# A change to a kernel

A Trainium2 kernel in raw Bass. Each change is traced through the code before it is run; then its result is given, and at the end why.

## The inputs

From the reference program:

~~~python
kernel_name = 'mk_gnn_ffn_d1_gnn_r16_9a5b85'
~~~

The reference program's inputs, by name, type and shape:

~~~text
x: float32 [3125, 256]
src: int32 [103125]
dst: int32 [103125]
L0_gnn_W_in: float32 [256, 256]
L0_gnn_b_in: float32 [256]
L0_gnn_W_out: float32 [256, 256]
L0_gnn_b_out: float32 [256]
L0_ffn_gamma: float32 [256]
L0_ffn_beta: float32 [256]
L0_ffn_Wr: float32 [256, 8]
L0_ffn_br: float32 [8]
L0_ffn_W1: float32 [8, 256, 512]
L0_ffn_b1: float32 [8, 512]
L0_ffn_W2: float32 [8, 512, 256]
L0_ffn_b2: float32 [8, 256]
~~~

## The kernel

This version passes the check below. Parts that the changes do not touch are left out, as marked.

~~~python
from contextlib import ExitStack
import concourse.bass as bass
from concourse import mybir
F32 = mybir.dt.float32
F16 = mybir.dt.float16
I32 = mybir.dt.int32
I16 = mybir.dt.int16
ALU = mybir.AluOpType
ACT = mybir.ActivationFunctionType
AX = mybir.AxisListType
ROUND = 1.5 * 2.0**23
def gnn_ffn(nc, x, src, dst, edges, W_inT, b_in, W_outT, b_out, gamma, beta, Wr, br, W1, b1, W2, b2, out):
    N, D = x.shape
    E = src.shape[0]
    NP = 125
    T = N // NP
    DK = D // 128
    WIN = 5
    NR = T // WIN
    Q = WIN * T
    SL = 2
    SLOTS = SL * NP
    GRAN = 25
    ROWS = (E - SLOTS) // GRAN + 1
    COARSE = E // GRAN // NP
    STEPS = 6
    PAIRS = [(t, min(2, T - t)) for t in range(0, T, 2)]
    NPAIR = len(PAIRS)
    C = WIN * SL
    NB = T // WIN
    EARLY = T - WIN
    EC = E // NP
    assert N < 2**15 and EC % GRAN == 0
    assert N == NP * T and E % (GRAN * NP) == 0 and (E - SLOTS) % GRAN == 0
    NE, _, H = W1.shape
    HK = H // 128
    TOP = 2
    WP = H // 128
    WH = DK * H // 2
    assert DK * H == WP * D and STEPS - 2 == NE // 2 and WP <= WIN - 1 and NE // 2 < WIN and 2 * WH == HK * D
    FT = (TOP * N + NE * 127) // 128
    CB = 10
    assert T * TOP % CB == 0
    FU = 8
    FR = 4
    EARLY_AT = 2
    XR = 4
    LAG = 3
    HX = 25
    HX_EVERY = 2
    assert N % HX == 0 and T + 1 + HX * HX_EVERY <= 3 * T + 1
    assert FT % FU == 0
    EU = 5
    PARTS = ((0, (T + 1) // 2), ((T + 1) // 2, T // 2))
# ... lines 55 to 63 stand in the diff
    h_dram = nc.dram_tensor("h_dram", (N, D), F32, kind="Internal").ap()
    hx_dram = nc.dram_tensor("hx_dram", (N, D), F32, kind="Internal").ap()
    w16_dram = nc.dram_tensor("w16_dram", (NE * 2 * 128, 2 * WP * D), F16, kind="Internal").ap()
    w16_v = w16_dram.rearrange("(e l k) (n w) -> e l k n w", e=NE, l=2, n=2)
    x_v = x.rearrange("(p t) f -> p t f", t=T)
    h_v = h_dram.rearrange("(p t) f -> p t f", t=T)
    hx_v = hx_dram.rearrange("(p t) f -> p t f", t=T)
    early_v = early_dram.rearrange("(p t) f -> p t f", t=T)
    term_v = term_dram.rearrange("(p t) f -> p t f", t=T)
    with ExitStack() as ctx:
        def sb(name, shape, dt):
            return ctx.enter_context(nc.sbuf_tensor(name, shape, dt))
        def sem(name):
            return ctx.enter_context(nc.semaphore(name))
        ADJ = T * T * NP
        REG = 3126
        adj = sb("adj", [128, T * REG], F16)
        v_a = sb("v_a", [128, T * 2 * D], F16)
        v_b = sb("v_b", [128, T * 2 * D], F16)
        ps = ctx.enter_context(nc.psum_tensor("ps", [128, 8, 512], F32))
        def over(buf, at, n, dt, parts=128):
            size = 4 if dt in (F32, I32) else 2
            assert at % size == 0
            v = buf[0:parts, at // 2:at // 2 + n * size // 2]
            return v if dt == F16 else v.bitcast(dt)
        def of_tile(flat, i, u, at, n):
            dt, size = flat.dtype, 2 if flat.dtype == F16 else 4
            tiles = flat.bitcast(mybir.dt.uint8).rearrange("p (i u b) -> p i u b", i=T // WIN, u=WIN)
            group = bass.ds(i, 1) if not isinstance(i, int) else slice(i, i + 1)
            return tiles[:, group, u, at * size:(at + n) * size].rearrange("p a b -> p (a b)").bitcast(dt)
        adj_w = adj[0:NP, 0:ADJ].rearrange("b (r q p) -> b r q p", r=NR, q=Q)
        va = v_a[0:NP, :].rearrange("p (t f) -> p t f", t=T)
        vb = v_b[0:NP, :].rearrange("p (t f) -> p t f", t=T)
        cinv = sb("cinv", [128, STEPS, T], F32)
        h_ring = sb("h_ring", [128, 2, D], F32)
        t_hi = sb("t_hi", [128, D], F32)
        w_hi16 = sb("w_hi16", [128, WH], F16)
        w_max = sb("w_max", [128, 2 * NE * 2], F32)
        w_top = sb("w_top", [128, 2 * NE], F32)[:, :]
        w_all = sb("w_all", [128, 2 * NE], F32)[:, :]
        sw = sb("sw", [128, 2 * NE], F32)[:, :]
        iw = sb("iw", [128, 2 * NE], F32)[:, :]
        scale = sb("scale", [128, 2], F32)
        in_windows = sb("in_windows", [128, 1], F32)
        ones_col = sb("ones_col", [128, 1], F32)
        covered = sb("covered", [1, 1], I32)
        at = (T - WIN) * T * NP * 2
        x_flat = over(adj, at, T * D, F32, NP)
        x_all = x_flat.rearrange("p (t f) -> p t f", t=T)
        at = 0
        def take(n, dt, parts=128):
            nonlocal at
            v = over(adj, at, n, dt, parts)
            at += (n * (4 if dt in (F32, I32) else 2) + 3) // 4 * 4
# ... lines 118 to 123 left out
        above = take(COARSE * N // WIN, F16, NP).rearrange("p (j g) -> p j g", j=COARSE)
# ... lines 125 to 134 left out
        iota_g = take(N // WIN, F16)
# ... lines 136 to 138 left out
        count_row = take(N // WIN, F32)
# ... lines 140 to 168 left out
        def take_b(n, dt):
            nonlocal at
            v = over(v_b, at, n, dt, NP)
# ... lines 172 to 176 left out
        v_early = [take_b(2 * D, F16) for _ in range(3)]
        assert at <= T * 2 * D * 2
        x1 = adj[0:NP, :].bitcast(F32).rearrange("p (t r) -> p t r", t=T)[:, :, 0:D]
        XW = 2 * D
        EW = DK * H
        assert EW == HK * D and XW + 2 * EW + 2 * D <= REG
        ex8 = adj[:, :].bitcast(mybir.dt.uint8).rearrange("p (t r) -> p t r", t=T)
        ex16 = adj[:, :].rearrange("p (t r) -> p t r", t=T)
        ex32 = adj[:, :].bitcast(F32).rearrange("p (t r) -> p t r", t=T)
        PARTS_W = ((0, 2), (1, 3))
        ex8_of = [adj[:, part * REG:T * REG].bitcast(mybir.dt.uint8).rearrange("p (t r) -> p t r", t=T - part) for part in PARTS_W[0]]
        def w_block(part, layer, low, at, n):
            at = 2 * (XW + low * EW + at)
            return ex8_of[layer][:, bass.ds(part, 1), at:at + 2 * n].rearrange("p a w -> p (a w)").bitcast(F16)
        def w_both(part):
            return ex16[:, part, XW:XW + 2 * EW].rearrange("p a w -> p (a w)")
        def w_spare(buf):
            at = EARLY * 2 * D * 2
            raw = [over(buf, at + k * WH * 4, WH, F32) for k in range(2)]
            return raw, over(buf, at + 2 * WH * 4, WH, F16)
        assert 2 * WH * 4 + WH * 2 <= WIN * 2 * D * 2
        def b2_part(part):
            at = XW // 2 + EW
            return ex32[:, part, at:at + D].rearrange("p a w -> p (a w)")
        def taker(buf):
            used = [0]
            def take(n, dt, parts=128):
                v = over(buf, used[0], n, dt, parts)
                used[0] += (n * (4 if dt in (F32, I32) else 2) + 3) // 4 * 4
                assert used[0] <= (T * REG * 2 if buf is adj else T * 2 * D * 2), used
                return v
            return take
        fa = taker(v_a)
        ident2 = fa(128, F32)
        ident16 = fa(128, F16)
        ones2 = fa(128, F32)
        ga_bc, be_bc = fa(D, F32), fa(D, F32)
        wr_sb = fa(DK * NE, F32).rearrange("k (b e) -> k b e", b=DK)
        br_bc = fa(NE, F32)
        lg = fa(T * NE, F32, NP).rearrange("p (t e) -> p t e", t=T)
        stats2 = fa(6, F32, NP)
        mv_t = fa(2, F32, NP)
        mv2 = fa(2 * T, F32, NP).rearrange("p (t s) -> p t s", s=2)
        ve2, sd2, rt2 = (fa(WIN, F32, NP) for _ in range(3))
        ve3, sd3, rt3 = (fa(1, F32, NP) for _ in range(3))
        rr = fa(T, F32, NP)
        gb_max = fa(2, F32)
        gb_sq = fa(2, F32)
        xn_sq = fa(2, F32)
        xs_scale = fa(2, F32)
        pow_i = fa(NE, I32)
        pow_j = fa(NE, I32)
        sh, ih, g1, g2 = (fa(NE, F32) for _ in range(4))
        b1T = fa(NE * HK, F32)
# ... lines 231 to 237 stand in the diff
        low_scatters = fa(1, I32, 1)
        exp_of, part_of = (over(adj, ((T - 1) * REG + XW) * 2 + 4 * D * FR + n * 4 * FT, FT, I32)
                                      for n in range(2))
        xn2 = [fa(D, F32, NP) for _ in range(WIN)]
        xnT = [fa(DK * NP, F32).rearrange("k (b p) -> k b p", b=DK) for _ in range(2)]
        xs_f = fa(WIN * 2 * D, F16)
        xs_r = [xs_f[0:NP, j * 2 * D:(j + 1) * 2 * D] for j in range(WIN)]
        fb = taker(v_b)
        oh_pos = fb(T * TOP * 128, F16, NP).rearrange("p (n x c) -> p n x c", x=128, c=CB)
        oh1, oh2, tmp1, tmp2, both, sum_a, sum_b, pos = (fb(T * NE, F32, NP).rearrange("p (t e) -> p t e", t=T) for _ in range(8))
        per_p = fb(NE, F32, NP)
        totals, tiles_a, tiles_b, tiles_c = (fb(NE, F32) for _ in range(4))
        slot_base = fb(NE, F32, NP)
        s_top, s_all, s_tile, s_pin = (fb(T * TOP, F32, NP) for _ in range(4))
        swap, w_a, w_b = (fb(T, F32, NP) for _ in range(3))
        low_top = fb(1, F32, NP)
        low_end = fb(1, F32, 1)
        tok_p, tok_b, dest, empty, expert = (fb(FT, F32) for _ in range(5))
        le_tiles = fb(FT * NE, F32).rearrange("p (j e) -> p j e", e=NE)
        assert XW + 128 * CB <= REG and NE // 2 * 5 < T - 1
        iota_xc = over(adj, ((T - 2) * REG + XW) * 2, 128 * CB, F16, NP).rearrange("p (x c) -> p x c", c=CB)
# ... lines 259 to 264 stand in the diff
        xT16 = [fc(2 * D, F16).rearrange("k (b s) -> k b s", b=2 * DK) for _ in range(XR)]
        h_g = [fc(H, F32) for _ in range(2)]
        h_hi = [fc(H, F16).rearrange("h (b s) -> h b s", b=HK) for _ in range(FR)]
        h_lo = [fc(H, F16).rearrange("h (b s) -> h b s", b=HK) for _ in range(FR)]
        at_y = ((T - 1) * REG + XW) * 2
        y_sb = [over(adj, at_y + r * D * 4, D, F32) for r in range(FR)]
        assert XW + 2 * WIN * D <= REG
        Y_PARTS = ((4, 9, 14, 19, 20), (0, 1, 2, 3, 5))
        y_in = [[over(adj, (Y_PARTS[k][i] * REG + XW) * 2, WIN * D, F32, NP).rearrange("p (t f) -> p t f", t=WIN) for k in range(TOP)]
                for i in range(NB)]
        fe = taker(adj)
        src_e, dst_i = fe(EC, I32, NP), fe(EC, I32, NP)
        dst_e = fe(EC, F32, NP)
        node = fe(N, F32, NP).rearrange("e (t p) -> e t p", t=T)
        oh_e = [fe(PARTS[0][1] * NP, F32, NP).rearrange("e (t p) -> e t p", p=NP) for _ in range(EU)]
        rows_e = [fe(D, F32, NP) for _ in range(EU)]
        src_col = [fe(1, I32, NP) for _ in range(EU)]
        ones_e, zeros_e = fe(1, F32, NP), fe(512, F32, 1)
        k_inv = fe(STEPS, F32, NP)
        deg_e = fe(T, F32, NP)
        term_e = fe(T * D, F32, NP).rearrange("p (t f) -> p t f", t=T)
        h_e = fe(T * D, F32, NP).rearrange("p (t f) -> p t f", t=T)
        names = """dst_in w_in_in iotas ident_ok above_ok count_sum count_row_ok count_ok start_ok deg_ok scale_ok
            early_back early_hi gathered keys_ok keyT_ps keyT_q stats_ok std_ok bound_ok ball_ok xn_ok xT_ps xT_ok h_ps
            silu_ok hw_ps hi_act h_act v_ready oh_ready win_ps win_out tile_ps hi_ok psum_read h_used f_const pool_const bo_mat
            ve_ok sd_ok z_ok xn2_ok xnT_ps xnT_ok lg_ps lg_ok xhi_ok xs_ok piece_used piece_hi w16_out
            b2_in w_in w_top_ok w_all_ok b1_top_ok b1_all_ok wsc_ok hx_ok ex_in ex_ok cnt_in cnt_ok rt_const rt_by_c rt_done tables_ok tok_ps idx_ok low_in low_ps low_ok
            pool_turn cover_sum cover_ps cover_ok term_ok e_const e_in e_col e_oh e_mm e_acc e_read e_term e_rows
            xg_T xgT_ok ffn_h gelu_ok hs_ok ffn_y y_ok y2_ok comb_ok""".split()
        S = {n: sem(n) for n in names}
        h_in = [sem(f"h_in{r}") for r in range(2)]
        h_out = [sem(f"h_out{r}") for r in range(3)]
        x_in = [sem(f"x_in{i}") for i in range(NB)]
        early_out = [sem(f"early_out{r}") for r in range(3)]
        xs_out = [sem(f"xs_out{r}") for r in range(WIN)]
        piece_in = [sem(f"piece_in{r}") for r in range(2)]
        g_in = [sem(f"g_in{r}") for r in range(FU)]
        y_out = [sem(f"y_out{r}") for r in range(FR)]
        yc_in = [[sem(f"y{k}_in{i}") for i in range(NB)] for k in range(TOP)]
        out_sem = sem("out_sem")
        e_gathered = [sem(f"e_gathered{r}") for r in range(EU)]
        block = ctx.enter_context(nc.Block())
        HALVES = (slice(0, 112), slice(112, NP))
        RB = [0, 1, 2, 0, 1]
        DIGITS_AT, KEYS_AT, FIRST_AT, DEGREES_AT = 3, 3, 5, 4
        ROOTS = ((0, 2 * WIN), (2 * WIN, T))
        PRIOR = [(2, 0), (2, 0), (1, 0), (2, 1), (2, 1)]
        LAST = (STEPS - 1) * T
        def ring(d, u):
            return RB[(u - d) % WIN]
        def uses(i, u, d):
            w = (u - d) % WIN
            group = i + (u - d - w) // WIN
            return PRIOR[w][0] * group + PRIOR[w][1]
        def need(eng, s, value):
            if not (isinstance(value, int) and value <= 0):
                eng.wait_ge(s, value)
        def loaded(table, most):
            def load(j, eng):
                _, values = nc.values_load_multi_w_load_instructions(
                    table[0:1, j:j + 1], engines=[eng.engine], min_val=0, max_val=most,
                    skip_runtime_bounds_check_because="a minimum with it made the table")
                return values[0]
            return load
        experts = loaded(exp_of, NE - 1)
        parts = loaded(part_of, T - 3)
        def has_unit(i, u):
            return u > 0 and (not isinstance(i, int) or 1 <= i <= NE // 2)
        def twin(u, d):
            return (u - d) % WIN % 2
        def earlier(m, u, d):
            return m - d - (0 if (u - d) % WIN == 0 else 1)
        def rows(flat, w):
            at = w if isinstance(w, int) else None
            return flat[:, slice(at, at + 1) if at is not None else bass.ds(w, 1), :].rearrange("p a f -> p (a f)")
        def w_half(s, i, u):
            e, half = bass.ds(2 * i + u // 2, 1), u % 2
            if s % 2 == 1:
                return W1[e, half * 128:half * 128 + 128, :].rearrange("a k h -> k (a h)"), "k (b h) -> k b h", 1
            return W2[e, half * 256:half * 256 + 256, :].rearrange("a (b h) d -> h (a b) d", h=128), "k (b h) -> k b h", 2
        def w16_half(s, i, u, low):
            e, half = bass.ds(2 * i + u // 2, 1), u % 2
            return w16_v[e, (s - 3):(s - 2), :, low, half * WH:(half + 1) * WH].rearrange("a b k w -> k (a b w)")
        def step_dest(s):
            return v_b if s % 2 == 0 else v_a
        H_OUT = [32 * len(range(slot, NPAIR, 3)) for slot in range(3)]
# ... lines 351 to 395 left out
        def _(sp):
# ... lines 397 to 454 left out
            sp.wait_ge(S["term_ok"], 1)
# ... lines 456 to 493 left out
            landed = sp.value_load(low_scatters, min_val=16, max_val=16 * (FT // FR))
            for r in range(FR):
                sp.wait_ge(y_out[r], landed)
            for i in range(NB):
                for part in HALVES:
                    sp.dma_start(y_in[i][0][part], y_v[0, part, i * WIN:(i + 1) * WIN, :]).then_inc(yc_in[0][i], 16)
# ... lines 500 to 505 left out
        def _(pool):
            g = nc.gpsimd
            g.iota(iota_g, [[1, N // WIN]], base=0, channel_multiplier=0, allow_small_or_imprecise_dtypes=True)
            g.iota(iota_row, [[1, 128]], base=0, channel_multiplier=0, allow_small_or_imprecise_dtypes=True)
            g.iota(iota_col, [[0, 1]], base=0, channel_multiplier=1, allow_small_or_imprecise_dtypes=True)
            g.memset(ones_col[:, :], 1.0)
            g.memset(ones16[:, :], 1.0).then_inc(S["iotas"], 1)
            g.iota(win_base, [[WIN, NR]], base=0, channel_multiplier=T, allow_small_or_imprecise_dtypes=True)
            g.iota(iota_x, [[1, 128], [0, SL]], base=0, channel_multiplier=0,
                   allow_small_or_imprecise_dtypes=True).then_inc(S["iotas"], 1)
# ... lines 516 to 518 left out
            for r in range(NR):
                g.indirect_dma_start(g_edges[:, r, :, :].rearrange("p s k -> p (s k)"), None, edge_rows,
                                     bass.IndirectOffsetOnAxis(ap=start_row[0:NP, r:r + 1], axis=0),
                                     ).then_inc(S["gathered"], 16)
            def sums(n, done):
                part = slice(n * N // HX, (n + 1) * N // HX)
                rows = N // HX
                g.dma_start(hx_dram[part, :], h_dram[part, :]).then_inc(S["hx_ok"], 16)
                pool.wait_ge(S["hx_ok"], done + 16)
                g.dma_start(hx_dram[part, :], x[part, :], max_dma_last_dim=8192, accum_op=ALU.add).then_inc(S["hx_ok"], 16)
                pool.wait_ge(S["hx_ok"], done + 32)
                g.dma_start(hx_dram[part, :], bass.AP(b_out.tensor, 0, [[0, rows], [1, D]]), accum_op=ALU.add).then_inc(S["hx_ok"], 16)
                pool.wait_ge(S["hx_ok"], done + 48)
            for slot in range(3):
                pool.wait_ge(h_out[slot], H_OUT[slot])
            for n in range(HX):
                pool.wait_ge(S["tile_ps"], T + 1 + n * HX_EVERY)
                sums(n, 48 * n)
            pool.wait_ge(S["w_top_ok"], 1)
            g.partition_all_reduce(w_all, w_top, 128, bass.bass_isa.ReduceOp.max).then_inc(S["w_all_ok"], 1)
            pool.wait_ge(S["cover_ok"], 1)
            fast = pool.value_load(covered[:, :], min_val=0, max_val=1)
            with pool.If(fast == 0):
                pool.wait_ge(S["v_ready"], T * STEPS)
                for slot in range(3):
                    pool.wait_ge(h_out[slot], H_OUT[slot])
                g.dma_start(src_e, src.rearrange("(p e) -> p e", p=NP)).then_inc(S["e_in"], 16)
                g.dma_start(dst_i, dst.rearrange("(p e) -> p e", p=NP)).then_inc(S["e_in"], 16)
                g.dma_start(h_e, h_v).then_inc(S["e_in"], 16)
                g.dma_start(term_v, h_v).then_inc(S["e_rows"], 16)
                g.iota(node, [[1, T], [T, NP]], base=0, channel_multiplier=0, allow_small_or_imprecise_dtypes=True)
                g.memset(ones_e, 1.0)
                for s in range(STEPS):
                    g.memset(k_inv[:, s:s + 1], 1.0 / (STEPS - s))
                g.memset(zeros_e, 0.0).then_inc(S["e_const"], 1)
                pool.wait_ge(S["e_in"], 48)
                with pool.Fori(0, STEPS) as s:
                    pool.wait_ge(S["e_rows"], s * 16 + 16)
                    pool.sem_inc(S["pool_turn"], 1)
                    for part in range(2):
                        with pool.Fori(0, EC // EU) as i:
                            for u in range(EU):
                                n = s * (2 * EC) + i * EU + (part * EC + u)
                                pool.wait_ge(S["e_mm"], n + 1)
                                pool.sem_inc(S["pool_turn"], 1)
                                g.tensor_copy(src_col[u], src_e[:, bass.ds(i * EU + u, 1)]).then_inc(S["e_col"], 1)
                                pool.wait_ge(S["e_col"], n + 1)
                                pool.sem_inc(S["pool_turn"], 1)
                                g.indirect_dma_start(rows_e[u], None, term_dram,
                                                     bass.IndirectOffsetOnAxis(ap=src_col[u], axis=0)).then_inc(e_gathered[u], 16)
                    pool.wait_ge(S["e_term"], s + 1)
                    pool.sem_inc(S["pool_turn"], 1)
                    g.dma_start(term_v, term_e).then_inc(S["e_rows"], 16)
                pool.wait_ge(S["e_rows"], 16 * (STEPS + 1))
                g.dma_start(h_v, term_e).then_inc(S["e_rows"], 16)
                pool.wait_ge(S["e_rows"], 16 * (STEPS + 2))
                for n in range(HX):
                    sums(n, 48 * (HX + n))
                pool.wait_ge(S["hx_ok"], 96 * HX)
            pool.wait_ge(S["term_ok"], 1)
            g.memset(ident2, 0.0)
            g.memset(ident16, 0.0)
            g.memset(ones2, 1.0)
# ... lines 582 to 587 stand in the diff
            g.affine_select(out=ident16, in_=ident16, compare_op=ALU.not_equal, fill=1.0, base=0, pattern=[[-1, 128]], channel_multiplier=1)
            g.affine_select(out=tri, in_=tri, compare_op=ALU.is_gt, fill=0.0, base=0, pattern=[[1, NP]],
                            channel_multiplier=-1).then_inc(S["pool_const"], 1)
            pool.wait_ge(S["f_const"], 80)
            def body(i, u, has):
                m = 5 * i + u
                if has(5):
                    add_beta(m - 5, u)
                if isinstance(i, int) and m == WIN - 1:
                    pool.wait_ge(S["b1_top_ok"], 1)
                    g.partition_all_reduce(b1_all, b1_top, 128, bass.bass_isa.ReduceOp.max).then_inc(S["b1_all_ok"], 1)
            def add_beta(w, slot):
                pool.wait_ge(S["z_ok"], w + 1)
                g.tensor_tensor(xn2[slot], xn2[slot], be_bc[0:NP, :], ALU.add).then_inc(S["xn2_ok"], 1)
            last_step(pool, body)
            for w in range(T - WIN, T):
                add_beta(w, w % WIN)
            pool.wait_ge(S["tile_ps"], LAST + T)
            g.iota(iota_xc, [[1, 128], [0, CB]], base=0, channel_multiplier=0, allow_small_or_imprecise_dtypes=True)
            g.iota(chunk16, [[CB, T * TOP // CB], [1, CB]], base=0, channel_multiplier=0,
                   allow_small_or_imprecise_dtypes=True).then_inc(S["rt_const"], 1)
            for r in range(WIN):
                pool.wait_ge(xs_out[r], 16 * NB)
            pool.wait_ge(S["idx_ok"], 1)
            def gather(j):
                u = j % FU
                if j >= FU:
# ... lines 615 to 629 stand in the diff
        def _(act):
            a = nc.scalar
            act.dma_start(w_inT, W_inT.rearrange("(b k) o -> k b o", k=128)).then_inc(S["w_in_in"], 16)
            act.dma_start(w_outT, W_outT.rearrange("(b o) f -> o b f", o=128)).then_inc(S["w_in_in"], 16)
            act.dma_start(b_col, b_in.rearrange("(b o) -> o b", o=128), allow_slow_non_contiguous=True).then_inc(S["w_in_in"], 16)
            for i in range(NB):
                for part in HALVES:
                    act.dma_start(x_all[part, i * WIN:(i + 1) * WIN, :], x_v[part, i * WIN:(i + 1) * WIN, :]).then_inc(x_in[i], 16)
            act.wait_ge(S["count_sum"], 1)
            a.activation(count_row[0:1, :], ps[0:1, 2:4, :].rearrange("p k c -> p (k c)")[:, 0:N // WIN], ACT.Copy).then_inc(S["count_row_ok"], 1)
            def roots(k):
                t0, t1 = ROOTS[k]
                act.wait_ge(S["stats_ok"], k + 1)
                a.activation(rstd[0:NP, t0:t1], ve[0:NP, t0:t1], ACT.Sqrt).then_inc(S["std_ok"], 1)
            roots(0)
            def transposed(n):
                w = PAIRS[n][1] * NP
                act.wait_ge(S["xT_ps"], n + 1)
                need(act, S["h_ps"], n - 1)
                a.activation(xT[n % 2][:, :, 0:w], ps[:, 0, 0:DK * w].rearrange("k (b p) -> k b p", b=DK), ACT.Copy).then_inc(S["xT_ok"], 1)
            def silu(n):
                w = PAIRS[n][1] * NP
                act.wait_ge(S["h_ps"], n + 1)
                need(act, S["hw_ps"], n - 1)
                for b in range(DK):
                    last = a.activation(hT[n % 2][:, b, 0:w], ps[:, 1, b * w:(b + 1) * w], ACT.Silu, bias=b_col[:, b:b + 1])
                last.then_inc(S["silu_ok"], 1)
            def features(n):
                t, m = PAIRS[n]
                act.wait_ge(S["hw_ps"], n + 1)
                if n == 0:
                    act.wait_ge(S["scale_ok"], 1)
                y = ps[0:NP, 6, 0:m * D]
                need(act, h_out[n % 3], 32 * (n // 3))
                need(act, S["v_ready"], tiles_to(n - 2))
                a.activation(h_f[n % 3][0:NP, 0:m * D], y, ACT.Copy).then_inc(S["h_act"], m)
                a.activation(va[:, t:t + m, 0:D], y.rearrange("p (t f) -> p t f", t=m), ACT.Copy,
                             scale=scale[0:NP, 0:1]).then_inc(S["hi_act"], 1)
            def window(r, i, u, slot=None):
                bt = T * r + WIN * i + u
                act.wait_ge(S["win_ps"], bt + 1 + 2)
                cells = win_cells(RB[u] if slot is None else slot)[0:NP].rearrange("b (c q) -> b c q", q=128)[:, :, 0:Q]
                row = bass.ds(r, 1) if not isinstance(r, int) else slice(r, r + 1)
                a.activation(adj_w[:, row, :, bass.ds(T * i + WIN * u, WIN)].rearrange("b o q p -> b (o q) p"),
                             cells.rearrange("b c q -> b q c"), ACT.Copy).then_inc(S["win_out"], 1)
            for n in range(NPAIR + 3):
                if n < NPAIR:
                    transposed(n)
                if 1 <= n <= NPAIR:
                    silu(n - 1)
                if n == 2:
                    roots(1)
                if 2 <= n <= NPAIR + 1:
                    features(n - 2)
# ... lines 684 to 756 left out
            def high_rows(w, slot, stored):
                act.wait_ge(S["xn2_ok"], w + 1)
                need(act, xs_out[slot], 16 * stored)
                a.activation(xs_r[slot][:, 0:D], xn2[slot], ACT.Copy, scale=xs_scale[0:NP, 0:1]).then_inc(S["xhi_ok"], 1)
            def transposed_rows(w, k, used):
                act.wait_ge(S["xnT_ps"], w + 1)
                need(act, S["lg_ps"], used)
# ... lines 764 to 774 left out
            for n in range(T * TOP // CB):
                act.wait_ge(S["rt_by_c"], n + 1)
                by_p = planes[:, n, 0:FT, :]
# ... lines 778 to 780 left out
            def tile(j, e):
                r = j % 2
                act.wait_ge(S["ffn_h"], j + 1)
                need(act, S["hs_ok"], j - 1)
# ... lines 785 to 789 left out
            for j in range(FT):
                e_next = experts(j + 1, act) if j + 1 < FT else None
                tile(j, e)
                e = e_next
            for r in range(FR):
                act.wait_ge(y_out[r], 16 * (FT // FR))
            for i in range(NB):
                for part in HALVES:
                    act.dma_start(y_in[i][1][part], y_v[1, part, i * WIN:(i + 1) * WIN, :]).then_inc(yc_in[1][i], 16)
# ... lines 799 to 805 left out
        def _(dve):
# ... lines 807 to 816 left out
            v.tensor_scalar(ident_16, iota_row, iota_col, None, ALU.is_equal)
            v.tensor_scalar(ident, iota_row, iota_col, None, ALU.is_equal).then_inc(S["ident_ok"], 1)
# ... lines 819 to 858 left out
            def normalise(n):
                t0, m = PAIRS[n]
                need(dve, S["xT_ps"], n - 2)
# ... lines 862 to 892 left out
            def one_hots(r, i, u):
# ... lines 894 to 896 left out
                v.tensor_tensor(one_hot_bq[RB[u]], iota_x[:, None, :, :].broadcast_to(pairs),
                                mine[:, :, None, :].broadcast_to(pairs), ALU.is_equal).then_inc(S["oh_ready"], 1)
# ... lines 899 to 921 left out
            def degrees(k):
                per_d = deg[0:NP, :].rearrange("p (r d) -> p d r", d=WIN)
                if k == 0:
                    for d in range(WIN):
                        v.tensor_scalar(dl_eq[:, d, :, :].rearrange("p r s -> p (r s)"), e_d, float(d), None, ALU.is_equal)
# ... lines 927 to 935 left out
                if k == 4:
# ... lines 937 to 943 left out
                    v.drain().then_inc(S["cover_sum"], 1)
# ... lines 945 to 965 left out
            def early(i, u):
                need(dve, early_out[RB[u]], 16 * uses(i, u, 0))
# ... lines 968 to 1021 left out
            dve.wait_ge(S["cover_ps"], 1)
            v.tensor_scalar(covered[:, :], ps[0:1, 7, 0:1], float(E), None, ALU.is_equal)
            v.drain().then_inc(S["cover_ok"], 1)
# ... lines 1025 to 1033 left out
            with dve.If(fast == 0):
                dve.wait_ge(S["e_const"], 1)
                dve.wait_ge(S["e_in"], 48)
                v.tensor_copy(dst_e, dst_i)
                v.drain()
                with dve.Fori(0, STEPS) as s:
                    for part, (t0, count) in enumerate(PARTS):
                        with dve.Fori(0, EC // EU) as i:
                            for u in range(EU):
                                dve.wait_ge(S["e_mm"], s * (2 * EC) + i * EU + (part * EC + u + 1))
                                v.tensor_scalar(oh_e[u][:, 0:count, :], node[:, t0:t0 + count, :], dst_e[:, bass.ds(i * EU + u, 1)], None,
                                                ALU.is_equal).then_inc(S["e_oh"], 1)
                        dve.wait_ge(S["e_acc"], 2 * s + (part + 1))
                        dve.wait_ge(S["e_rows"], s * 16 + 16)
# ... lines 1048 to 1056 left out
                        v.drain().then_inc(S["e_read"], 1)
                    dve.sem_inc(S["e_term"], 1)
                dve.wait_ge(S["e_rows"], 16 * (STEPS + 2))
# ... lines 1060 to 1063 left out
            v.drain().then_inc(S["term_ok"], 1)
# ... lines 1065 to 1109 left out
            def body(i, u, has):
# ... lines 1111 to 1127 left out
                if has(5):
                    w = m - 5
                    v.drain()
                    need(dve, S["xnT_ps"], w - 4)
                    need(dve, S["xhi_ok"], w - 4)
# ... lines 1133 to 1174 left out
            def one_hot(out_, logits, m):
                v.tensor_tensor(tmp1, logits, m[:, :, None].broadcast_to(bte), ALU.is_equal)
# ... lines 1177 to 1181 left out
                v.tensor_tensor(out_, e8, n1[:, :, None].broadcast_to(bte), ALU.is_equal)
# ... lines 1183 to 1224 left out
            v.drain()
            v.tensor_tensor(pos, pos, slot_base[:, None, :].broadcast_to(bte), ALU.add)
            v.drain()
            for k, oh in enumerate((oh1, oh2)):
                v.tensor_tensor(tmp1, oh, pos, ALU.mult)
                v.drain()
                v.tensor_reduce(s_top[:, k * T:(k + 1) * T], tmp1, AX.X, ALU.add)
                v.drain()
            v.tensor_tensor(s_all[:, 0:T], s_top[:, 0:T], s_top[:, T:2 * T], ALU.min)
            v.tensor_tensor(s_all[:, T:2 * T], s_top[:, 0:T], s_top[:, T:2 * T], ALU.max)
            v.drain()
            v.tensor_scalar(s_tile, s_all, 1.0 / 128, 1.0 / 256 - 0.5, ALU.mult, ALU.add)
            v.drain()
            v.tensor_scalar(s_tile, s_tile, ROUND, ROUND, ALU.add, ALU.subtract)
            v.drain()
            v.scalar_tensor_tensor(s_pin, s_tile, -128.0, s_all, ALU.mult, ALU.add)
            for r in range(WIN):
                dve.wait_ge(xs_out[r], 16 * NB)
            v.drain()
            v.tensor_copy(pin16.rearrange("p n c -> p (n c)"), s_pin)
            v.tensor_copy(tile16.rearrange("p n c -> p (n c)"), s_tile)
            dve.wait_ge(S["rt_const"], 1)
            v.drain()
            for n in range(T * TOP // CB):
                def along(row, width):
                    return row[:, n:n + 1, :].broadcast_to([NP, width, CB])
                by_p, by_c = planes[:, n, 0:FT, :], planes[:, n, FT:PL, :]
                v.tensor_tensor(by_p, iota_xc[:, 0:FT, :], along(tile16, FT), ALU.is_equal)
                v.tensor_tensor(oh_pos[:, n, :, :], iota_xc, along(pin16, 128), ALU.is_equal)
                v.drain()
                v.tensor_tensor(by_c, by_p, along(chunk16, FT), ALU.mult).then_inc(S["rt_by_c"], 1)
            dve.wait_ge(S["ex_ok"], 1)
            v.tensor_scalar(den, ex2, 1.0, None, ALU.add)
            v.drain()
            v.reciprocal(w_top1, den)
            v.drain()
            v.tensor_tensor(w_top2, ex2, w_top1, ALU.mult)
            v.tensor_tensor(swap, s_top[:, 0:T], s_all[:, 0:T], ALU.subtract)
            v.drain()
            v.tensor_scalar(swap, swap, 0.0, None, ALU.is_gt)
            v.tensor_reduce(low_top, s_tile[:, 0:T], AX.X, ALU.max)
            v.drain().then_inc(S["low_in"], 1)
            v.tensor_tensor(w_a, w_top1, swap, ALU.mult)
            v.tensor_tensor(w_b, w_top2, swap, ALU.mult)
            v.drain()
            v.tensor_tensor(w_top1, w_top1, w_a, ALU.subtract)
            v.tensor_tensor(w_top2, w_top2, w_b, ALU.subtract)
            v.drain()
            v.tensor_tensor(w_top1, w_top1, w_b, ALU.add)
            v.tensor_tensor(w_top2, w_top2, w_a, ALU.add)
            v.tensor_tensor(le_tiles, tile_row[:, :, None].broadcast_to([128, FT, NE]),
                            ends[:, None, :].broadcast_to([128, FT, NE]), ALU.is_ge)
            v.drain()
            v.tensor_reduce(expert, le_tiles, AX.X, ALU.add)
# ... lines 1279 to 1285 stand in the diff
            v.tensor_scalar(tok_b, tok_b, float(T), None, ALU.is_ge)
            v.drain()
            v.scalar_tensor_tensor(tok_p, tok_b, -float(T), tok_p, ALU.mult, ALU.add)
            v.drain()
            v.scalar_tensor_tensor(dest, tok_b, float(N), tok_p, ALU.mult, ALU.add)
            v.tensor_scalar(idx_g, tok_p, 0.0, None, ALU.max)
            v.drain()
            v.tensor_tensor(dest, dest, empty, ALU.add)
            v.drain()
            v.tensor_copy(idx_s, dest)
            v.drain().then_inc(S["idx_ok"], 1)
            v.tensor_scalar(expert, expert, float(NE - 1), None, ALU.min)
            v.drain()
            v.tensor_copy(exp_of, expert)
            v.tensor_scalar(tok_p, expert, 0.5, -0.25, ALU.mult, ALU.add)
            v.drain()
            v.tensor_scalar(tok_p, tok_p, ROUND, ROUND, ALU.add, ALU.subtract)
            v.drain()
            v.scalar_tensor_tensor(part_of, tok_p, 3.0, expert, ALU.mult, ALU.add)
            v.drain().then_inc(S["tables_ok"], 1)
            dve.wait_ge(S["low_ps"], 1)
            v.tensor_reduce(low_end, ps[0:1, 7, 16:16 + NP], AX.X, ALU.max)
            v.drain()
            v.tensor_scalar(low_end, low_end, 1.0 / FR, 0.5 / FR - 0.5, ALU.mult, ALU.add)
            v.drain()
            v.tensor_scalar(low_end, low_end, ROUND, ROUND, ALU.add, ALU.subtract)
            v.drain()
            v.tensor_scalar(low_scatters, low_end, 16.0, 16.0, ALU.mult, ALU.add)
            v.drain().then_inc(S["low_ok"], 1)
            dve.wait_ge(S["b2_in"], 16 * NE)
            def transposed(j):
                u, r = j % FU, j % 2
                dve.wait_ge(S["xg_T"], j + 1)
                need(dve, S["ffn_h"], j - XR + 1)
                v.tensor_copy(xT16[u % XR], ps[:, r, :].bitcast(F16)[:, 0:2 * D].rearrange("k (b s) -> k b s", b=2 * DK)).then_inc(S["xgT_ok"], 1)
            def hidden(j, b, e, part):
                u, r = j % FU, j % 2
                dve.wait_ge(S["gelu_ok"], j + 1)
                need(dve, S["ffn_y"], j - FR + 1)
                hh, hl = h_hi[u % FR].rearrange("h b s -> h (b s)"), h_lo[u % FR].rearrange("h b s -> h (b s)")
                v.tensor_scalar(hh, h_g[r], sh[:, bass.ds(e, 1)], None, ALU.mult)
                v.drain()
                v.scalar_tensor_tensor(hl, h_g[r], sh[:, bass.ds(e, 1)], hh, ALU.mult, ALU.subtract).then_inc(S["hs_ok"], 1)
            def result(j, b, e, part, alone):
                u, r = j % FU, j % 2
                dve.wait_ge(S["ffn_y"], j + 1)
                need(dve, y_out[j % FR], 16 * (j // FR))
                v.scalar_tensor_tensor(y_sb[u % FR], ps[:, 4 + r, 0:D], g2[:, bass.ds(e, 1)], b2_part(bass.ds(part, 1)),
                                       ALU.mult, ALU.add).then_inc(S["y_ok"], 1)
            ffn_tiles(dve, FT, FU, LAG, (experts, parts), 1, transposed, hidden, result)
            for i in range(NB):
                dve.wait_ge(yc_in[0][i], 32)
                for t in range(WIN):
                    n = i * WIN + t
                    v.scalar_tensor_tensor(x1[:, n, :], y_in[i][0][:, t, :], w_top1[:, n:n + 1], x1[:, n, :], ALU.mult, ALU.add)
# ... lines 1341 to 1345 left out
        def _(pe):
            te = nc.tensor
            pe.wait_ge(S["iotas"], 1)
            for j in range(COARSE):
                pe.wait_ge(S["above_ok"], j + 1)
                for bank, (c0, c1) in enumerate(((0, 512), (512, N // WIN))):
# ... lines 1352 to 1360 left out
            def transposed(n):
                m = PAIRS[n][1]
                pe.wait_ge(S["xn_ok"], tiles_to(n + 1))
                need(pe, S["xT_ok"], n)
# ... lines 1365 to 1369 left out
            def hidden(n):
                w = PAIRS[n][1] * NP
                pe.wait_ge(S["xT_ok"], n + 1)
                need(pe, S["silu_ok"], n)
# ... lines 1374 to 1378 left out
            def features(n):
                m = PAIRS[n][1]
                pe.wait_ge(S["silu_ok"], n + 1)
                need(pe, S["hi_act"], n)
# ... lines 1383 to 1395 left out
            def windows(r, i, u, slot=None):
                bt = T * r + WIN * i + u
                pe.wait_ge(S["oh_ready"], bt + 1)
                need(pe, S["win_out"], bt - 1)
# ... lines 1400 to 1435 left out
            pe.wait_ge(S["cover_sum"], 1)
            te.matmul(ps[0:1, 7, 0:1], in_windows[0:NP, :], ones_col[0:NP, :], start=True, stop=True).then_inc(S["cover_ps"], 1)
# ... lines 1438 to 1453 left out
            pe.wait_ge(S["cover_ok"], 1)
# ... lines 1455 to 1458 left out
            with pe.If(fast == 0):
                pe.wait_ge(S["psum_read"], LAST + 5)
                pe.wait_ge(S["e_const"], 1)
                pe.sem_inc(S["e_mm"], EU)
                pe.sem_inc(S["e_read"], 1)
                with pe.Fori(0, STEPS) as s:
                    for part, (t0, count) in enumerate(PARTS):
                        banks = [(b, min(512, count * D - b * 512)) for b in range((count + 1) // 2)] + [(7, count)]
                        pe.wait_ge(S["e_read"], 2 * s + (part + 1))
                        for b, n in banks:
                            te.matmul(ps[0:NP, b, 0:n], zeros_e[:, 0:NP], zeros_e[:, 0:n], start=True, stop=False)
                        with pe.Fori(0, EC // EU) as i:
                            for u in range(EU):
                                pe.wait_ge(S["e_oh"], s * (2 * EC) + i * EU + (part * EC + u + 1))
# ... lines 1473 to 1476 left out
                                last.then_inc(S["e_mm"], 1)
                        for b, n in banks:
                            last = te.matmul(ps[0:NP, b, 0:n], zeros_e[:, 0:NP], zeros_e[:, 0:n], start=False, stop=True)
                        last.then_inc(S["e_acc"], 1)
            pe.wait_ge(S["term_ok"], 1)
# ... lines 1482 to 1499 left out
            def transposed_rows(w, slot, k, used):
                pe.wait_ge(S["xn2_ok"], w + 1)
                need(pe, S["xnT_ok"], used)
# ... lines 1503 to 1505 left out
            def logits(w, k, used):
                pe.wait_ge(S["xnT_ok"], w + 1)
                need(pe, S["lg_ok"], used)
# ... lines 1509 to 1519 left out
            for c in range(T * TOP):
                if c % CB == 0:
                    pe.wait_ge(S["rt_done"], c // CB + 1)
                last = te.matmul(ps[:, 0, 0:PL], oh_pos[:, c // CB, :, c % CB], planes[:, c // CB, :, c % CB],
                                 start=(c == 0), stop=(c == T * TOP - 1))
# ... lines 1525 to 1529 left out
            def transposed(j):
                u, r = j % FU, j % 2
                pe.wait_ge(g_in[u], 16 * (j // FU + 1))
# ... lines 1533 to 1537 left out
            def hidden(j, b, home):
                u, r = j % FU, j % 2
                if b == 0:
                    if j < LAG:
                        pe.wait_ge(S["xgT_ok"], j + 1)
                    need(pe, S["gelu_ok"], j - 1)
# ... lines 1544 to 1551 left out
            def result(j, b, part, alone):
                u, r = j % FU, j % 2
# ... lines 1554 to 1564 left out
            ffn_tiles(pe, FT, FU, LAG, (parts,), HK, transposed, hidden, result)
# ... lines 1566 to 1593 left out
def kernel(**inputs):
# ... lines 1595 to 1599 left out
    for name in _INS:
        a = np.ascontiguousarray(inputs[name].T if name in ("L0_gnn_W_in", "L0_gnn_W_out") else inputs[name])
        arrays[name] = a
        args.append(nc.dram_tensor(name, a.shape, mybir.dt.from_np(a.dtype), kind="ExternalInput").ap())
        if name == "dst":
            arrays["edges"] = np.ascontiguousarray(np.stack([arrays["src"], arrays["dst"]], axis=1))
            args.append(nc.dram_tensor("edges", arrays["edges"].shape, I32, kind="ExternalInput").ap())
    out = nc.dram_tensor("out", inputs["x"].shape, F32, kind="ExternalOutput").ap()
    gnn_ffn(nc, *args, out)
    return run_bass_kernel_spmd(nc, [arrays], core_ids=[0]).results[0]["out"]
~~~

## The check

Each version is built for the chip and then run in the instruction-level simulator with its race detector on. The run must end, and the outputs must be finite and agree with the reference within bounds. A version can fail by a data race, a semaphore race, a deadlock, NaN or inf, wrong values, a read of memory that it has not written, or a refusal by the build. The simulator fills memory that was never written with NaN and refuses most reads of bytes that still belong to an earlier tile.

## Change 1, to the kernel above

~~~diff
--- before.py
+++ after.py
@@ -55,9 +55,9 @@
     assert EC % EU == 0 and PARTS[0][1] * D <= 7 * 512
     term_dram = nc.dram_tensor("term_dram", (N, D), F32, kind="Internal").ap()
     xs_dram = nc.dram_tensor("xs_dram", (N, 2 * D), F16, kind="Internal").ap()
-    y_dram = nc.dram_tensor("y_dram", (TOP * N, D), F32, kind="Internal").ap()
+    y_dram = nc.dram_tensor("y_dram", (TOP * N + FT, D), F32, kind="Internal").ap()
     xs_v = xs_dram.rearrange("(p t) f -> p t f", t=T)
-    y_v = y_dram.rearrange("(k p t) f -> k p t f", k=TOP, t=T)
+    y_v = y_dram[0:TOP * N, :].rearrange("(k p t) f -> k p t f", k=TOP, t=T)
     out_v = out.rearrange("(p t) f -> p t f", t=T)
     edge_rows = edges.rearrange("(j g) k -> j (g k)", g=GRAN)
     early_dram = nc.dram_tensor("early_dram", (N, 2 * D), F16, kind="Internal").ap()
@@ -231,7 +231,7 @@
         b1_top, b1_all = fa(NE, F32), fa(NE, F32)
         tri = fa(NP, F32, NP)
         iota_e8 = fa(NE, F32, NP)
-        tile_row = fa(FT, F32)
+        tile_row, spare_row = fa(FT, F32), fa(FT, F32)
         p_plus1 = fa(1, F32)
         w_top1, w_top2 = fa(T, F32, NP), fa(T, F32, NP)
         idx_g, idx_s = fa(FT, I32), fa(FT, I32)
@@ -259,6 +259,8 @@
         pin16, tile16, chunk16 = (fb(T * TOP, F16, NP).rearrange("p (n c) -> p n c", c=CB) for _ in range(3))
         m1, m2, n1, ex2, den = (fb(T, F32, NP) for _ in range(5))
         PL = 2 * FT
+        PACE = 160
+        paces = over(v_a, T * 2 * D * 2 - 4 * PACE, PACE, F32)
         planes = over(v_a, T * 2 * D * 2 - T * TOP * PL * 2, T * TOP * PL, F16, NP).rearrange("p (n y c) -> p n y c", y=PL, c=CB)
         fc = taker(v_b)
         x_g = [fc(2 * D, F16) for _ in range(FU)]
@@ -582,6 +584,7 @@
             g.memset(tri, 1.0)
             g.iota(iota_e8, [[1, NE]], base=-NE, channel_multiplier=0, allow_small_or_imprecise_dtypes=True)
             g.iota(tile_row, [[1, FT]], base=0, channel_multiplier=0, allow_small_or_imprecise_dtypes=True)
+            g.iota(spare_row, [[1, FT]], base=TOP * N + T, channel_multiplier=0, allow_small_or_imprecise_dtypes=True)
             g.iota(p_plus1, [[0, 1]], base=1, channel_multiplier=1, allow_small_or_imprecise_dtypes=True).then_inc(S["bo_mat"], 1)
             pool.wait_ge(S["bo_mat"], 1)
             g.affine_select(out=ident2, in_=ident2, compare_op=ALU.not_equal, fill=1.0, base=0, pattern=[[-1, 128]], channel_multiplier=1)
@@ -615,15 +618,18 @@
                     pool.wait_ge(S["xg_T"], j - FU + 1)
                 g.indirect_dma_start(x_g[u], None, xs_dram,
                                      bass.IndirectOffsetOnAxis(ap=idx_g[:, j:j + 1], axis=0)).then_inc(g_in[u], 16)
+            def pause():
+                g.iota(paces, [[1, PACE]], base=0, channel_multiplier=0, allow_small_or_imprecise_dtypes=True)
             def scatter(j):
                 r = j % FR
                 pool.wait_ge(S["y_ok"], j + 1)
-                g.indirect_dma_start(y_dram, bass.IndirectOffsetOnAxis(ap=idx_s[:, j:j + 1], axis=0), y_sb[r], None,
-                                     bounds_check=TOP * N - 1, oob_is_err=False).then_inc(y_out[r], 16)
+                pause()
+                g.indirect_dma_start(y_dram, bass.IndirectOffsetOnAxis(ap=idx_s[:, j:j + 1], axis=0), y_sb[r], None).then_inc(y_out[r], 16)
             for j in range(FU - 1):
                 gather(j)
             for j in range(FT):
                 if j + FU - 1 < FT:
+                    pause()
                     gather(j + FU - 1)
                 scatter(j)
         @block.scalar
@@ -1279,7 +1285,7 @@
             v.drain()
             dve.wait_ge(S["tok_ps"], 1)
             v.tensor_scalar(tok_p, ps[:, 0, 0:FT], -1.0, float(T), ALU.add, ALU.mult)
-            v.tensor_scalar(empty, ps[:, 0, 0:FT], 0.0, 4.0 * TOP * N, ALU.is_equal, ALU.mult)
+            v.scalar_tensor_tensor(empty, ps[:, 0, 0:FT], 0.0, spare_row, ALU.is_equal, ALU.mult)
             v.tensor_copy(tok_b, ps[:, 0, FT:PL])
             v.drain()
             v.tensor_tensor(tok_p, tok_p, tok_b, ALU.add)
~~~

### Trace

1. The hunks, in order.
 - `y_dram` grows from `TOP * N` to `TOP * N + FT` rows, and `y_v` views only the first `TOP * N`.
 - `spare_row` joins `tile_row` in the `fa` region of `v_a`, so later `fa` buffers move up.
 - `paces` is an overlay of 160 F32 at the end of `v_a`.
 - A Pool `iota` fills `spare_row`.
 - `pause()` is a Pool `iota` into `paces`, before each scatter and before each late gather.
 - The scatter loses `bounds_check` and `oob_is_err`.
 - On DVE, `empty` is now computed by `scalar_tensor_tensor` with `spare_row`.

2. Shapes. `adj_w` needs T * T * 125 <= T * 3126, and Q is a window of 125 columns, so T = 25 and N = 3125. Feature pairs fill one 512-word bank, so D = 256 and DK = 2. `XW + 2 * EW + 2 * D <= REG` gives 1024 + 4H <= 3126, which fits H = 512. `STEPS - 2 == NE // 2` gives NE = 8. Then FT = (6250 + 1016) // 128 = 56, a multiple of FU = 8. `y_dram` has 6306 rows.

3. Does every destination stay in range without the bounds check? For an empty slot the PSUM count is 0. `tok_p = (0 - 1) * 25` = -25, and `tok_b` = 0, so the sum stays -25. `tok_b >= T` gives 0, and the next line leaves -25. `dest` = 0 * 3125 - 25 = -25. `empty` = (0 == 0) * (6250 + 25 + j) = 6275 + j. The sum is 6250 + j: 6250 for j = 0, 6278 for j = 28, 6305 for j = 55. The last row of the tensor is 6305, so the range is exact. The added T in the iota base cancels the -T.

4. Filled slots: the count is p + 1, so `is_equal` gives 0 and `empty` is 0. `dest` is k * N + token, at most 6249. All values are exact in F32. `idx_g` for empty slots is max(-25, 0) = 0, so the gather reads token 0, a written row, and `y_sb` is computed from it.

5. Duplicate rows: several partitions of scatter j may write row 6250 + j. The Trainium skill's DMA page says that with repeated indices in one plain scatter one writer's data lands. Which writer wins is immaterial if nobody reads the row. `y_v = y_dram[0:TOP * N, :]` leaves those rows out, and both loads into `y_in` use `y_v`. Different tiles have different spare rows, so scatters still in flight together do not meet there. The rearrange of 6250 rows into k=2, p=125, t=25 is whole.

6. SP reads `y_v[0]` after `landed`, while scatters of high tiles may still be in flight. Their real indices are k = 1 rows, and the new writes go to 6250 and above. Neither falls in rows 0 to 3124. The ACT loads wait `16 * (FT // FR)` = 224 on every `y_out`, which is all scatters. Semaphore counts are unchanged: one increment of 16 per scatter, 14 per slot.

7. Operands of the new `empty`: in0 is PSUM bank 0, columns 0:56, and in1 is `spare_row` in SBUF, [128, 56] F32. There is one PSUM tensor input, which VectorE accepts. The output is [128, 56] F32.

8. Is `spare_row` written before DVE reads it? Its iota comes before the `p_plus1` iota that increments `bo_mat`, and before the later Pool iota of `chunk16` that increments `rt_const`. DVE runs `dve.wait_ge(S["rt_const"], 1)` before it computes `empty`. Each Q7 core takes its instructions in order, so that completion covers the earlier iota on every core. Ordered.

9. Room in `v_a`, which holds 25 * 512 * 2 = 25600 bytes. Constants through `b1T` come to 4980. `b1_top` and `b1_all` reach 5044, `tri` 5544, `iota_e8` 5576, the two rows of 224 reach 6024, and `p_plus1`, `w_top1/2`, `idx_g/s` and `low_scatters` reach 6680. `xn2` ends at 11800, `xnT` at 13800 and `xs_f` at 18920. The taker's assertion holds.

10. Does the shift of 224 bytes create an overlap with `planes`? `planes` takes 50 * 112 * 2 = 11200 bytes, from 14400 to 25600. `xnT` now ends at 13800, still below. `xs_f` overlapped it before and still does, and DVE waits `xs_out[r], 16 * NB` before it writes `planes`. `w_spare` would start at 20480, above `xs_f`. No new pair arises.

11. `paces` is bytes 24960 to 25600, the tail of `planes`. Pool reaches the first `pause()` only after `pool.wait_ge(S["idx_ok"], 1)`. DVE raises `idx_ok` after `dve.wait_ge(S["tok_ps"], 1)`, behind the matmuls reading `planes`, each behind `rt_done`, with ACT's and DVE's plane work feeding it. The printed FFN buffers lie in `v_b` and `adj`, and the `v_a` constants lie below 6680. Nothing printed touches the tail afterwards.

12. Does repeated `pause()` race with itself? For j = 0 there are two pauses with a gather and a `y_ok` wait between; at j = 28 the same; from j = 49 only the scatter's pause remains. All write the same values on one engine. The Trainium skill's GPSIMD page warns of a Pool read of partitions that a different core wrote. Here there is no read, and core k writes only its own 16 partitions, in its own order. That is a write after a write within one core. The skill does not say how a detector counts it, so a small doubt stays.

13. Deadlock: `pause()` waits for nothing and increments nothing. Gather waits on `xg_T` and scatter waits on `y_ok` keep their order, so it only delays Pool. GpSimd writing F32 to SBUF is legal, and no PSUM is touched.

14. Forecast. No certain fault was found. The riskiest new access is the unbounded scatter to row 6250 + j, closed by `base=TOP * N + T` against the -T of an empty slot and by the `TOP * N + FT` rows. Next is `paces` over `planes`, closed by `idx_ok` behind `tok_ps`. The remaining doubt is how duplicate rows and unfenced repeated Pool writes are judged. The version is expected to pass.

Verdict before the run: it passes the check (chance of passing: 77 in 100).

### Result

The version failed with a data race.

~~~text
RaceCondition: Single-core race (core 0)
WRITE(v_a) without proper synchronization with prior op WRITE(v_a) which is Pool instruction #145, but this WRITE is only synchronized with Pool instructions through #137.
Prior Instruction I-1697 :  PL Iota out=[dt.float32@v_a_set+6240:[[6400, 128], [1, 160]]] pattern=[[1, 160]] base=0 channel_multiplier=0 
Current Instruction I-1702 :  PL Iota wait:S[y_ok]>=1 out=[dt.float32@v_a_set+6240:[[6400, 128], [1, 160]]] pattern=[[1, 160]] base=0 channel_multiplier=0 
~~~

## Trying a fix

The message names two Pool writes of `v_a`: prior I-1697, which is Pool #145, and current I-1702, ordered only behind Pool through #137. Both have 160 F32 at element 6240, byte 24960, which is `paces`. I-1697 is the `pause()` before gather(7). I-1702, with `y_ok>=1`, is the one in scatter(0). Its wait proves a DVE result, not that the first iota has completed, and a Pool iota without `then_inc` gives nothing to wait on. The line of `pause()` set this off. Step 12 met the pair but took Pool's own order for enough. All 49 + 56 = 105 pauses write these bytes, so every neighbouring pair needs a completion wait. 105 separate 640-byte targets would not fit `v_a`, so a counted semaphore inside `pause()` mends every call.

~~~diff
--- before.py
+++ after.py
@@ -293,5 +293,5 @@
             b2_in w_in w_top_ok w_all_ok b1_top_ok b1_all_ok wsc_ok hx_ok ex_in ex_ok cnt_in cnt_ok rt_const rt_by_c rt_done tables_ok tok_ps idx_ok low_in low_ps low_ok
             pool_turn cover_sum cover_ps cover_ok term_ok e_const e_in e_col e_oh e_mm e_acc e_read e_term e_rows
-            xg_T xgT_ok ffn_h gelu_ok hs_ok ffn_y y_ok y2_ok comb_ok""".split()
+            xg_T xgT_ok ffn_h gelu_ok hs_ok ffn_y y_ok y2_ok comb_ok pace_ok""".split()
         S = {n: sem(n) for n in names}
         h_in = [sem(f"h_in{r}") for r in range(2)]
@@ -619,6 +619,10 @@
                 g.indirect_dma_start(x_g[u], None, xs_dram,
                                      bass.IndirectOffsetOnAxis(ap=idx_g[:, j:j + 1], axis=0)).then_inc(g_in[u], 16)
+            paused = [0]
             def pause():
-                g.iota(paces, [[1, PACE]], base=0, channel_multiplier=0, allow_small_or_imprecise_dtypes=True)
+                need(pool, S["pace_ok"], paused[0])
+                g.iota(paces, [[1, PACE]], base=0, channel_multiplier=0,
+                       allow_small_or_imprecise_dtypes=True).then_inc(S["pace_ok"], 1)
+                paused[0] += 1
             def scatter(j):
                 r = j % FR
~~~

Pause n waits for `pace_ok` to reach n, the completions of all earlier pauses, then adds one itself. The next increment comes after that wait, so the semaphore does not race, and the wait needs only work already issued, so it cannot deadlock. The printed lists make 145 semaphores, now 146, against the 256 on the core, of which some are reserved. What remains is how duplicate rows within one unbounded scatter are judged, and any left-out later use of the tail of `v_a`. Chance of passing: 84 in 100.

The patched version passed the check.

The run confirms that counted completions on `pace_ok` satisfy the check over every pause; the patched version was not run on a chip. The patch cures the reported fault by real order and gives up overlap between neighbouring pauses on different Q7 cores. The try's "gives nothing to wait on" is too strong: the `spare_row` iota has no `then_inc` either, yet a later Pool increment covers it. The run also reported no fault from the duplicate rows or from any left-out use of the tail of `v_a`, the two doubts that the try left open.

## Why change 1 failed

The deciding rule comes from the message: two Pool writes to the same bytes need a proven completion between them, and for this checker program order does not count. Before the change no `paces` existed, so Pool never rewrote these bytes in this loop, and the plane work on them was closed by `idx_ok`.

On a chip this pair would do no harm. The Trainium skill's GPSIMD page has each core run its share of instructions in order. Both iotas start at partition 0, so the same core rewrites the same partitions with identical values, and no printed line reads `paces`. The waits really order the writes, but here they mainly satisfy the checker. No chip run exists.

The trace in hindsight. Step 12 found the exact pair but closed it wrongly: "That is a write after a write within one core." That argument about the chip was allowed to stand for the checker's rule, which was left as "a small doubt". The step noted the `y_ok` wait without asking which Pool completions it carries. The printed chain behind `y_ok` runs through `g_in`, which reports gathers, not iotas.

Step 14 then ranked the scatter range above this place. It should have ranked the pair first, since the loop meets it on its first trip. Step 13 was right that no wait was added, but that same lack of an increment left the pair open.

These counts of steps 3, 6 and 9 hold on recount: destinations 6250 to 6305, 224 on each `y_out`, 6680 bytes of `v_a` constants, and `xs_f` ending at 18920.

To carry over. When a change makes GpSimd write one scratch buffer repeatedly, check that a wait or an explicit drain before each write proves the completion of the one before it, a wait through that write's own increment or the increment of a later Pool instruction that covers it. The checker here asks for it even where the same cores write the same values and the chip would not be harmed.
